# A change to a kernel

A Trainium2 kernel in Tile for eight cores. Each change is traced through the code before it is run; then its result is given, and at the end why.

## The inputs

From the reference program:

~~~python
kernel_name = 'mk_flamingo_gated_d1_seqx_r4_15d10f'
~~~

The reference program's inputs, by name, type and shape, before any split over the cores:

~~~text
x: bfloat16 [8, 100, 1024]
ctx_4096: bfloat16 [8, 361, 1024]
g_xattn: bfloat16 [1]
g_ffn: bfloat16 [1]
L0_xattn_Wq: bfloat16 [1024, 4096]
L0_xattn_Wk: bfloat16 [1024, 1024]
L0_xattn_Wv: bfloat16 [1024, 1024]
L0_xattn_Wo: bfloat16 [4096, 1024]
L0_xattn_q_norm_w: bfloat16 [128]
L0_xattn_k_norm_w: bfloat16 [128]
L0_ffn_router_w: bfloat16 [8, 1024]
L0_ffn_router_b: bfloat16 [8]
L0_ffn_A: bfloat16 [8, 16, 1024]
L0_ffn_Bm: bfloat16 [8, 1024, 16]
~~~

## The kernel

This version passes the check below.

~~~python
import math
from concourse import bass, mybir
from concourse.libnrt import (
    PhysicalAddress,
    get_dma_mask_from_physical,
    logical_to_physical_core_id,
)
BF = mybir.dt.bfloat16
F32 = mybir.dt.float32
ALU = mybir.AluOpType
AF = mybir.ActivationFunctionType
NQ = 100
NC_ = 361
NKV = NC_ + NQ
D = 1024
KT = 8
CTX = [(0, 128), (128, 128), (256, 105)]
TOK = [(0, 128), (128, 128), (256, 128), (384, 77)]
CH = 8
def input_shard_spec():
    ax = ("core_a", "core_b", "hbm")
    return {"x": (ax, None, None), "ctx_4096": (ax, None, None)}
def kernel(tc, ins, outs):
    nc = tc.nc
    x = ins["x"]
    ctx = ins["ctx_4096"]
    wq_d, wk_d, wv_d, wo_d = (ins["L0_xattn_W" + c] for c in "qkvo")
    out = outs[0]
    PSUM = bass.MemoryType.PSUM
    mm = nc.tensor.matmul
    from contextlib import ExitStack
    with ExitStack() as es:
        cst = es.enter_context(tc.tile_pool(name="cst", bufs=1))
        wrk = es.enter_context(tc.tile_pool(name="wrk", bufs=2))
        wp = es.enter_context(tc.tile_pool(name="wp", bufs=12))
        ps = es.enter_context(tc.tile_pool(name="ps", bufs=8, space=PSUM))
        def pt(shape, dt=F32, name="pt"):
            return ps.tile(shape, dt, tag="ps", name=name)
        ctx_sb = cst.tile([128, 3, D], BF, name="ctx_sb")
        x_sb = cst.tile([NQ, D], BF, name="x_sb")
        def wtile(name):
            return wp.tile([128, 4096], BF, tag="w", name=name)
        wk_r = wk_d[:, :].rearrange("(k p) n -> p k n", p=128)
        wv_r = wv_d[:, :].rearrange("(k p) n -> p k n", p=128)
        wq_r = wq_d[:, :].rearrange("(k p) n -> p k n", p=128)
        wo_r = wo_d[:, :].rearrange("(g j p) n -> g p j n", g=8, j=4)
        wk, wv, wq, wo = [], [], [], []
        for h in range(2):
            wk.append(wtile(f"wk{h}")[:].rearrange("p (k n) -> p k n", k=KT))
        def load_wk(eng, h, a, b):
            eng.dma_start(wk[h][:, a:b], wk_r[:, a:b, h * 512 : h * 512 + 512])
        for t, (s, n) in enumerate(CTX):
            (nc.scalar if t == 1 else nc.sync).dma_start(ctx_sb[:n, t], ctx[0, s : s + n, :])
        load_wk(nc.scalar, 0, 0, 2)
        nc.sync.dma_start(x_sb[:], x[0])
        nc.scalar.preload_act_table_set("natural_log_exp_and_others")
        load_wk(nc.sync, 0, 2, 4)
        load_wk(nc.sync, 0, 4, 8)
        load_wk(nc.sync, 1, 0, 4)
        load_wk(nc.sync, 1, 4, 8)
        ones = cst.tile([128, 128], BF, name="ones")
        nc.vector.memset(ones[:], 1.0)
        ident = cst.tile([128, 128], BF, name="ident")
        nc.gpsimd.affine_select(
            out=ident[:], in_=ones[:], compare_op=ALU.is_equal, fill=0.0, base=0,
            pattern=[[-1, 128]], channel_multiplier=1,
        )
        epst = cst.tile([128, 2], F32, name="epst")
        nc.vector.memset(epst[:, 0:1], 1e-5)
        nc.vector.memset(epst[:, 1:2], 128e-6)
        warm = pt([128, 128], name="warm")
        for _ in range(20):
            mm(warm[:], ones[:], ones[:], start=True, stop=True)
        qw = cst.tile([128, 1], BF, name="qw")
        kw = cst.tile([128, 1], BF, name="kw")
        gg = cst.tile([1, 2], BF, name="gg")
        rb = cst.tile([1, 8], BF, name="rb")
        nc.gpsimd.dma_start(qw[:], ins["L0_xattn_q_norm_w"][:].rearrange("(p o) -> p o", o=1))
        nc.gpsimd.dma_start(kw[:], ins["L0_xattn_k_norm_w"][:].rearrange("(p o) -> p o", o=1))
        nc.gpsimd.dma_start(gg[:, 0:1], ins["g_xattn"][:].rearrange("(p o) -> p o", o=1))
        nc.gpsimd.dma_start(gg[:, 1:2], ins["g_ffn"][:].rearrange("(p o) -> p o", o=1))
        nc.gpsimd.dma_start(rb[:], ins["L0_ffn_router_b"][:].rearrange("(p o) -> p o", p=1))
        for h in range(2):
            w = wtile(f"wv{h}")[:].rearrange("p (k n) -> p k n", k=KT)
            for a in range(0, KT, 4):
                nc.sync.dma_start(w[:, a : a + 4], wv_r[:, a : a + 4, h * 512 : h * 512 + 512])
            wv.append(w)
        a_sb = cst.tile([128, D], BF, name="a_sb")
        r_sb = cst.tile([8, D], BF, name="r_sb")
        bm_sb = cst.tile([128, 8, 128], BF, name="bm_sb")
        for g in range(8):
            w = wtile(f"wq{g}")[:].rearrange("p (k n) -> p k n", k=KT)
            nc.sync.dma_start(w, wq_r[:, :, g * 512 : g * 512 + 512])
            wq.append(w)
            if g == 1:
                nc.sync.dma_start(a_sb[:], ins["L0_ffn_A"][:, :, :].rearrange("e r d -> (e r) d"))
                nc.sync.dma_start(r_sb[:], ins["L0_ffn_router_w"][:, :])
                nc.sync.dma_start(bm_sb[:], ins["L0_ffn_Bm"][:, :, :].rearrange("e (p t) r -> p e (t r)", p=128))
        for g in range(8):
            w = wtile(f"wo{g}")[:].rearrange("p (j n) -> p j n", j=4)
            nc.sync.dma_start(w, wo_r[g])
            wo.append(w)
        def rsqrt(dst, src, n, which, scale=1.0):
            tmp = wrk.tile([n] + list(src.shape[1:]), F32, name=f"rt{which}_{src.free_size()}")
            nc.scalar.activation(tmp[:], src, AF.Ln, bias=epst[:n, which : which + 1], scale=scale)
            nc.scalar.activation(dst, tmp[:], AF.Exp, scale=-0.5)
        def row_stats(src, n, nm):
            st = wrk.tile([n, 2, 6], F32, name="st" + nm)
            for h in range(2):
                nc.vector.bn_stats(st[:, h], src[:n, h * 512 : h * 512 + 512])
            mv = wrk.tile([n, 2], F32, name="mv" + nm)
            nc.vector.bn_aggr(mv[:], st[:].rearrange("p a b -> p (a b)"))
            return mv
        region = tc.manual_schedule(engines={
            mybir.EngineType.PE, mybir.EngineType.Activation, mybir.EngineType.DVE,
        })
        es.enter_context(region)
        kvT = cst.tile([128, KT, NKV], BF, name="kvT", tag="kvT")
        def tr_block(src, n, col0):
            for hh in range(2):
                p = pt([128, 4, 128], BF, name="tp")
                for k in range(4):
                    kk = hh * 4 + k
                    nc.tensor.transpose(p[:, k, :n], src[:n, kk * 128 : kk * 128 + 128], ident[:n, :n])
                dst = kvT[:, hh * 4 : hh * 4 + 4, col0 : col0 + n]
                if hh == 0:
                    nc.vector.tensor_copy(dst, p[:, :, :n])
                else:
                    nc.scalar.copy(dst, p[:, :, :n])
        for t, (s, n) in enumerate(CTX):
            tr_block(ctx_sb[:, t], n, s)
        mv = row_stats(x_sb, NQ, "x")
        rs = wrk.tile([NQ, 1], F32, name="rs")
        rsqrt(rs[:], mv[:, 1:2], NQ, 0)
        xn = cst.tile([128, D], BF, tag="xnac", name="xn")
        nc.vector.tensor_scalar(xn[:NQ], x_sb[:], mv[:, 0:1], rs[:], ALU.subtract, ALU.mult)
        KTt = cst.tile([128, 8, NKV], BF, name="KTt")
        ksc = cst.tile([128, 4, 8], F32, name="ksc")
        ksqO = cst.tile([128, 8 * NKV + 56], BF, tag="ksqO", name="ksq")
        nc.vector.memset(ksqO[:, 8 * NKV :], 0.0)
        ksq = ksqO[:, : 8 * NKV].rearrange("p (h t) -> p h t", h=8)
        wqk = cst.tile([128, 1], F32, name="wqk")
        def kmm(pk, hb, k, lo, hi, first, last):
            for h in range(4):
                mm(pk[h][:, lo:hi], wk[hb][:, k, h * 128 : h * 128 + 128], kvT[:, k, lo:hi], start=first, stop=last)
        def kevac(pk, hb):
            for h in range(4):
                hh = hb * 4 + h
                nc.scalar.activation(ksq[:, hh], pk[h][:], AF.Square)
            for h in range(4):
                hh = hb * 4 + h
                nc.vector.tensor_scalar(KTt[:, hh], pk[h][:], wqk[:], None, ALU.mult)
        pk = [pt([128, NKV], name="pk") for _ in range(4)]
        for k in range(KT):
            kmm(pk, 0, k, 0, NC_, k == 0, False)
            if k == 5:
                tr_block(xn, NQ, NC_)
                nc.vector.tensor_scalar(wqk[:], qw[:], kw[:], math.sqrt(128.0), ALU.mult, ALU.mult)
        for k in range(KT):
            kmm(pk, 0, k, NC_, NKV, False, k == KT - 1)
        kevac(pk, 0)
        pk = [pt([128, NKV], name="pk") for _ in range(4)]
        for k in range(KT):
            kmm(pk, 1, k, 0, NKV, k == 0, k == KT - 1)
        kevac(pk, 1)
        V = cst.tile([128, 4, D], BF, name="V")
        def vproj(t):
            s, n = TOK[t]
            pv = [pt([128, 512], name="pvp") for _ in range(2)]
            for h in range(2):
                for k in range(KT):
                    mm(pv[h][:n], kvT[:, k, s : s + n], wv[h][:, k, :], start=(k == 0), stop=(k == KT - 1))
            nc.vector.tensor_copy(V[:n, t, 0:512], pv[0][:n])
            nc.scalar.copy(V[:n, t, 512:1024], pv[1][:n])
        xnT = lambda k: kvT[:, k, NC_:NKV]
        Qn = cst.tile([128, 8, 400], BF, name="Qn")
        tg = cst.tile([128, 2], F32, name="tg")
        tgh = cst.tile([128, 1], F32, name="tgh")
        qb = {}
        qsq = {}
        rq = {}
        def qproj(g, eng):
            pq = pt([128, 400], name="pq")
            for j in range(4):
                for k in range(KT):
                    mm(pq[:, j * NQ : j * NQ + NQ], wq[g][:, k, j * 128 : j * 128 + 128], xnT(k), start=(k == 0), stop=(k == KT - 1))
            qb[g] = wrk.tile([128, 400], BF, name="qb", bufs=3)
            if eng is nc.vector:
                nc.vector.tensor_copy(qb[g][:], pq[:])
            else:
                nc.scalar.copy(qb[g][:], pq[:])
        def qsquare(g):
            qsq[g] = wrk.tile([128, 400], BF, name="qsq")
            nc.vector.tensor_tensor(qsq[g][:], qb[g][:], qb[g][:], ALU.mult)
        pss = {}
        def qss(g):
            pss[g] = pt([128, 400], name="pss")
            mm(pss[g][:], ones[:], qsq[g][:], start=True, stop=True)
        def qrs(g):
            rq[g] = wrk.tile([128, 400], BF, name="rq")
            rsqrt(rq[g][:], pss[g][:], 128, 1)
        def qmul(g):
            nc.vector.tensor_tensor(Qn[:, g], qb[g][:], rq[g][:], ALU.mult)
        te = cst.tile([1, 2], F32, name="te")
        tgf = cst.tile([1, 2], F32, name="tgf")
        ones_f = cst.tile([1, 128], F32, name="ones_f")
        nc.gpsimd.memset(ones_f[:], 1.0)
        def tanh_gates():
            nc.scalar.activation(te[:], gg[:], AF.Exp, scale=2.0)
            nc.vector.tensor_scalar(te[:], te[:], 1.0, None, ALU.add)
            nc.vector.reciprocal(te[:], te[:])
            nc.vector.tensor_scalar(tgf[:], te[:], -2.0, 1.0, ALU.mult, ALU.add)
        def spread_gates():
            pg = pt([128, 2], name="pg")
            mm(pg[:], ones_f[:], tgf[:], start=True, stop=True)
            nc.vector.tensor_copy(tg[:], pg[:])
            nc.vector.tensor_scalar(tgh[:], tg[:, 1:2], 0.5, None, ALU.mult)
        vproj(0)
        kss = pt([128, 4, 8], name="kss")
        for t, (s, n) in enumerate(TOK):
            for hh in range(8):
                o = hh * NKV + s
                mm(kss[:, t, hh : hh + 1], ksqO[:, o : o + 128], ones[:, 0:1], start=True, stop=True)
        rsqrt(ksc[:], kss[:], 128, 1)
        tanh_gates()
        vproj(1)
        spread_gates()
        AR = cst.tile([128, KT, 138], BF, name="AR")
        nc.gpsimd.memset(AR[:, :, 136:138], 1.0 / D)
        BT = cst.tile([128, D], BF, name="BT")
        bmr = cst.tile([128, 8, 128], BF, name="bmr")
        rbb = cst.tile([NQ, 8], F32, name="rbb")
        ac = cst.tile([128, D], BF, tag="xnac", name="ac")
        rc = cst.tile([8, D], BF, name="rc")
        def ffn_center():
            for src, n, dst, nm in ((a_sb, 128, ac, "a"), (r_sb, 8, rc, "r")):
                m = row_stats(src, n, nm)
                nc.vector.tensor_scalar(dst[:n], src[:n], m[:, 0:1], None, ALU.subtract)
            for t in range(8):
                nc.gpsimd.tensor_copy(
                    bmr[:, t].rearrange("p (e r) -> p e r", r=16), bm_sb[:, :, t * 16 : t * 16 + 16]
                )
        def ffn_transposes():
            btv = BT[:].rearrange("q (p t) -> q t p", t=8)
            for hh in range(2):
                pa = pt([128, 4, 136], BF, name="pa")
                for k in range(4):
                    kk = hh * 4 + k
                    nc.tensor.transpose(pa[:, k, 0:128], ac[:, kk * 128 : kk * 128 + 128], ident[:])
                    nc.tensor.transpose(pa[:, k, 128:136], rc[:, kk * 128 : kk * 128 + 128], ident[:8, :8])
                nc.vector.tensor_copy(AR[:, hh * 4 : hh * 4 + 4, 0:136], pa[:])
                pb = pt([128, 4, 128], BF, name="pb")
                for k in range(4):
                    nc.tensor.transpose(pb[:, k], bmr[:, hh * 4 + k], ident[:])
                nc.scalar.mul(btv[:, hh * 4 : hh * 4 + 4, :], pb[:], tgh[:])
            pb8 = pt([NQ, 8], name="pb8")
            mm(pb8[:], ones[0:1, :NQ], rb[:], start=True, stop=True)
            nc.vector.tensor_copy(rbb[:], pb8[:])
        qproj(0, nc.scalar)
        qsquare(0)
        ffn_center()
        vproj(2)
        qss(0)
        qrs(0)
        qmul(0)
        qproj(1, nc.scalar)
        qsquare(1)
        ffn_transposes()
        qss(1)
        qrs(1)
        qmul(1)
        vproj(3)
        qproj(2, nc.scalar)
        esum = [cst.tile([128, 432], BF, name=f"esum{i}") for i in range(2)]
        for e in esum:
            nc.gpsimd.memset(e[:, 400:432], 1.0)
        rl = cst.tile([NQ, 8, 4], F32, name="rl")
        O = cst.tile([128, 8 * NKV + 56], BF, tag="ksqO", name="O")[:, :3200].rearrange("p (g n) -> p g n", g=8)
        P = {}
        po, bc, dg, pl, sc_ = {}, {}, {}, {}, {}
        def smm(g):
            sc_[g] = []
            for t, (s, n) in enumerate(TOK):
                p = pt([128, 400], name="sc")
                mm(p[:n], KTt[:, g, s : s + n], Qn[:, g], start=True, stop=True)
                sc_[g].append(p)
        def sexp(g):
            P[g] = []
            for t, (s, n) in enumerate(TOK):
                e = wrk.tile([128, 400], BF, name=f"e{t}")
                nc.scalar.activation(e[:n], sc_[g][t][:n], AF.Exp, scale=ksc[:n, t, g : g + 1])
                P[g].append(e)
        def esum_a(g):
            nc.vector.tensor_tensor(esum[g % 2][:, :400], P[g][0][:], P[g][1][:], ALU.add)
        def esum_b(g):
            n = TOK[3][1]
            nc.vector.tensor_tensor(esum[g % 2][:, :400], esum[g % 2][:, :400], P[g][2][:], ALU.add)
            nc.vector.tensor_tensor(esum[g % 2][:n, :400], esum[g % 2][:n, :400], P[g][3][:n], ALU.add)
        def plmm(g):
            pl[g] = pt([128, 4], name="pl")
            for j in range(4):
                mm(pl[g][:, j : j + 1], esum[g % 2][:, j * NQ : j * NQ + 128], ones[:, 0:1], start=True, stop=True)
        def recip(g):
            nc.vector.reciprocal(rl[:, g], pl[g][:NQ])
            dg[g] = wrk.tile([NQ, 4, NQ], BF, name="dg")
            nc.gpsimd.tensor_tensor(
                dg[g][:], ident[:NQ, :NQ].unsqueeze(1).to_broadcast([NQ, 4, NQ]),
                rl[:, g].unsqueeze(2).to_broadcast([NQ, 4, NQ]), ALU.mult,
            )
        def pvmm(g):
            po[g] = pt([128, 400], name="po")
            for t, (s, n) in enumerate(TOK):
                mm(po[g][:], V[:n, t, g * 128 : g * 128 + 128], P[g][t][:n], start=(t == 0), stop=(t == 3))
        ob = {}
        def obmul(g):
            ob[g] = wrk.tile([128, 400], BF, name="ob")
            nc.vector.tensor_scalar(ob[g][:], po[g][:], tg[:, 0:1], None, ALU.mult)
        def bcmm(g):
            bc[g] = pt([128, 400], name="bc")
            mm(bc[g][:], ones[:NQ, :], dg[g][:].rearrange("p a b -> p (a b)"), start=True, stop=True)
        def onorm(g):
            nc.vector.tensor_tensor(O[:, g], ob[g][:], bc[g][:], ALU.mult)
        HT = NQ // 2
        res = [cst.tile([HT, D], BF, name=f"res{a}") for a in range(2)]
        yT = {}
        def wostart(a):
            yT[a] = [pt([128, 4, HT], name="yT") for _ in range(2)]
            wofill(a)
        def wofill(a):
            for d in range(KT):
                mm(yT[a][d // 4][:, d % 4], x_sb[:, d * 128 : d * 128 + 128], ident[:NQ, a * HT : a * HT + HT], start=(d % 4 == 0), stop=False)
        def womm(a, g):
            for b in range(2):
                for j in range(4):
                    for d in range(4 * b, 4 * b + 4):
                        mm(yT[a][b][:, d % 4], wo[g][:, j, d * 128 : d * 128 + 128], O[:, g, j * NQ + a * HT : j * NQ + a * HT + HT], start=False, stop=(g == 7 and j == 3 and d % 4 == 3))
        for i in range(8):
            smm(i)
            sexp(i)
            if i >= 2:
                onorm(i - 2)
            if i + 2 < 8:
                qsquare(i + 2)
            if i >= 1:
                plmm(i - 1)
                recip(i - 1)
                pvmm(i - 1)
            esum_a(i)
            if i >= 1:
                obmul(i - 1)
            if i + 2 < 8:
                qss(i + 2)
                qrs(i + 2)
            if i + 3 < 8:
                qproj(i + 3, nc.scalar)
            else:
                if i == 5:
                    wostart(0)
                for g in ((0, 1), (2, 3), (4, 5))[i - 5]:
                    womm(0, g)
            esum_b(i)
            if i + 2 < 8:
                qmul(i + 2)
            if i >= 1:
                bcmm(i - 1)
        plmm(7)
        recip(7)
        onorm(6)
        pvmm(7)
        obmul(7)
        womm(0, 6)
        bcmm(7)
        onorm(7)
        cnt_f = cst.tile([NQ, 32], F32, name="cnt_f")
        cnt = cst.tile([NQ, 1], F32, name="cnt")
        cnt_b = cst.tile([NQ, 1], BF, name="cnt_b")
        flag = cst.tile([1, 1], mybir.dt.int32, name="flag")
        rlv = rl[:].rearrange("p a b -> p (a b)")
        nc.vector.tensor_scalar(cnt_f[:], rlv, 1e-20, None, ALU.is_gt)
        nc.vector.scalar_tensor_tensor(cnt_f[:], rlv, 1e20, cnt_f[:], ALU.is_lt, ALU.mult, accum_out=cnt[:])
        nc.vector.tensor_copy(cnt_b[:], cnt[:])
        pc = pt([128, 1], name="pc")
        mm(pc[:], ones[:NQ, :], cnt_b[:], start=True, stop=True)
        nc.vector.tensor_scalar(flag[:], pc[0:1], NQ * 32 - 0.5, None, ALU.is_lt)
        womm(0, 7)
        def safe_attention():
            ss = wp.tile([128, 2048], F32, tag="w", name="ss")[:, :1600].rearrange("p (t n) -> p t n", t=4)
            sb = cst.tile([128, KT, NKV], BF, tag="kvT", name="sb")[:, 0:4, 0:400]
            mxr = cst.tile([NQ, 4], F32, name="mxr")
            for g in range(8):
                smm(g)
                for t, (s, n) in enumerate(TOK):
                    nc.scalar.mul(ss[:n, t], sc_[g][t][:n], ksc[:n, t, g : g + 1])
                    nc.vector.tensor_copy(sb[:n, t], ss[:n, t])
                for j in range(4):
                    pT = pt([NQ, 512], BF, name="pT")
                    for t, (s, n) in enumerate(TOK):
                        nc.tensor.transpose(pT[:, s : s + n], sb[:n, t, j * NQ : j * NQ + NQ], ident[:n, :n])
                    nc.vector.tensor_reduce(mxr[:, j : j + 1], pT[:, :NKV], mybir.AxisListType.X, ALU.max)
                dm = wrk.tile([NQ, 4, NQ], BF, name="dg")
                nc.gpsimd.tensor_tensor(
                    dm[:], ident[:NQ, :NQ].unsqueeze(1).to_broadcast([NQ, 4, NQ]),
                    mxr[:].unsqueeze(2).to_broadcast([NQ, 4, NQ]), ALU.mult,
                )
                pm = pt([128, 400], name="pm")
                mm(pm[:], ones[:NQ, :], dm[:].rearrange("p a b -> p (a b)"), start=True, stop=True)
                P[g] = []
                for t, (s, n) in enumerate(TOK):
                    nc.vector.tensor_tensor(ss[:n, t], ss[:n, t], pm[:n], ALU.subtract)
                    e = wrk.tile([128, 400], BF, name=f"e{t}")
                    nc.scalar.activation(e[:n], ss[:n, t], AF.Exp)
                    P[g].append(e)
                esum_a(g)
                esum_b(g)
                plmm(g)
                recip(g)
                pvmm(g)
                obmul(g)
                bcmm(g)
                onorm(g)
            wofill(0)
            for g in range(8):
                womm(0, g)
        bad = nc.values_load(flag[:], min_val=0, max_val=1)
        with tc.If(bad > 0, preferred_fallthrough_block=False):
            safe_attention()
        wostart(1)
        womm(1, 0)
        hwT = [cst.tile([128, 128], BF, name=f"hwT{a}") for a in range(2)]
        yb = [cst.tile([128, 480], BF, name=f"yb{a}") for a in range(2)]
        ysq = [cst.tile([128, 480], BF, name=f"ysq{a}") for a in range(2)]
        for t in hwT:
            nc.gpsimd.memset(t[:], 0.0)
        for t in yb + ysq:
            nc.gpsimd.memset(t[:, 400:480], 0.0)
        class Half:
            def __init__(self, a):
                self.a = a
            def f(self, shape, nm, dt=F32):
                return cst.tile(shape, dt, name=f"{nm}{self.a}")
            def evac(self):
                a = self.a
                for b in range(2):
                    c = slice(b * 4 * HT, (b + 1) * 4 * HT)
                    nc.vector.tensor_copy(yb[a][:, c], yT[a][b][:].rearrange("p k t -> p (k t)"))
                    if b == 0:
                        nc.scalar.activation(ysq[a][:, c], yb[a][:, c], AF.Square)
                    else:
                        nc.vector.tensor_tensor(ysq[a][:, c], yb[a][:, c], yb[a][:, c], ALU.mult)
            def proj(self):
                a = self.a
                self.hp = hp = pt([128, HT + 10], name="hp")
                for k in range(KT):
                    mm(hp[:, 0:HT], AR[:, k, 0:128], yb[a][:, k * HT : k * HT + HT], start=(k == 0), stop=False)
                for k in range(KT):
                    mm(hp[:, HT : HT + 9], yb[a][:, k * HT : k * HT + 128], AR[:, k, 128:137], start=False, stop=(k == KT - 1))
                self.msq = pt([128, 1], name="msq")
                for k in range(KT):
                    mm(self.msq[:], ysq[a][:, k * HT : k * HT + 128], AR[:, k, 137:138], start=(k == 0), stop=(k == KT - 1))
                self.pf = [pt([128, 256], name="pf") for _ in range(4)]
                for k in range(KT):
                    mm(self.pf[k // 2][:, (k % 2) * 128 : (k % 2) * 128 + 128], yb[a][:, k * HT : k * HT + 128], ident[:], start=(k % 2 == 0), stop=False)
            def gates(self):
                n = HT
                f = self.f
                raw = self.hp[:n, HT : HT + 8]
                mean = self.hp[:n, HT + 8 : HT + 9]
                nm = f([n, 1], "nm")
                nc.vector.tensor_scalar(nm[:], mean, -1.0, None, ALU.mult)
                vb = f([n, 1], "vb")
                nc.vector.scalar_tensor_tensor(vb[:], mean, nm[:], epst[:n, 0:1], ALU.mult, ALU.add)
                ln = f([n, 1], "ln")
                nc.scalar.activation(ln[:], self.msq[:n], AF.Ln, bias=vb[:])
                r2 = f([n, 1], "r2")
                nc.scalar.activation(r2[:], ln[:], AF.Exp, scale=-0.5)
                lg = f([n, 8], "lg")
                nc.vector.scalar_tensor_tensor(lg[:], raw, r2[:], rbb[:n], ALU.mult, ALU.add)
                mx = f([n, 8], "mx")
                nc.vector.max(mx[:], lg[:])
                dl = f([n, 8], "dl")
                nc.vector.tensor_scalar(dl[:], lg[:], mx[:, 0:1], None, ALU.subtract)
                self.hT = f([128, n], "hT")
                nc.scalar.copy(self.hT[:], self.hp[:, 0:HT])
                ei = f([n, 8], "ei")
                nc.scalar.activation(ei[:], dl[:], AF.Exp)
                gt = f([n, 8], "gt")
                gs = f([n, 1], "gs")
                nc.vector.scalar_tensor_tensor(gt[:], lg[:], mx[:, 1:2], ei[:], ALU.is_ge, ALU.mult, accum_out=gs[:])
                self.gx = f([n, 8, 16], "gx", BF)
                nc.scalar.copy(self.gx[:], gt[:].unsqueeze(2).to_broadcast([n, 8, 16]))
                gr = f([n, 1], "gr")
                nc.vector.reciprocal(gr[:], gs[:])
                self.dn = f([n, n], "dn", BF)
                nc.vector.tensor_scalar(self.dn[:], ident[:n, :n], gr[:], r2[:], ALU.mult, ALU.mult)
            def gtr(self):
                n = HT
                phT = pt([128, n], name="phT")
                mm(phT[:], self.gx[:].rearrange("p e r -> p (e r)"), self.dn[:], start=True, stop=True)
                nc.vector.tensor_tensor(hwT[self.a][:, :n], self.hT[:], phT[:], ALU.mult)
            def final(self):
                for h in range(4):
                    c = slice(h * 256, h * 256 + 256)
                    mm(self.pf[h][:], hwT[self.a][:], BT[:, c], start=False, stop=True)
                    if h % 2 == 0:
                        nc.scalar.copy(res[self.a][:, c], self.pf[h][:HT])
                    else:
                        nc.vector.tensor_copy(res[self.a][:, c], self.pf[h][:HT])
        h0, h1 = Half(0), Half(1)
        h0.evac()
        womm(1, 1)
        h0.proj()
        h0.gates()
        for g in (2, 3, 4, 5):
            womm(1, g)
        h0.gtr()
        womm(1, 6)
        h0.final()
        womm(1, 7)
        h1.evac()
        h1.proj()
        h1.gates()
        h1.gtr()
        h1.final()
        gath = cst.tile([NQ, CH, D], BF, name="gath")
        POOL, SP = mybir.EngineType.Pool, mybir.EngineType.SP
        with tc.collective(replica_groups=[list(range(CH))], shared_outs=[gath[:]], sems=2) as cc:
            for arm in tc.SwitchCoreId([POOL, SP], n=512):
                me = arm.logical % CH
                base = arm.logical - me
                phys = lambda r: logical_to_physical_core_id(base + r, arm.node_id_4, trn_type="TRN2")
                dst = phys(0)
                if me == 0:
                    cc.wait_entry_barrier(synchronizes=[])
                    cnt = sum(get_dma_mask_from_physical(phys(r), dst).bit_count() for r in range(1, CH))
                    for a in range(2):
                        lo, hi = a * HT, a * HT + HT
                        nc.sync.dma_start(out[0, lo:hi], res[a][:])
                        cc.wait_inc(cc.sems[a], cnt, acquire=[gath[lo:hi]])
                        nc.sync.dma_start(out[1:CH, lo:hi].rearrange("b q d -> q b d"), gath[lo:hi, 1:CH, :])
                else:
                    pa = PhysicalAddress.from_phys(dst)
                    for a in range(2):
                        cc.remote_dma(
                            gath[a * HT : a * HT + HT, me, :], res[a][:], remote_sem=cc.sems[a],
                            pid=pa.pnc, routing_id=pa.rid,
                            dma_engine_mask=get_dma_mask_from_physical(arm.pa.phys, dst),
                        )
~~~

## The check

Each version is built for the chip and then run in the instruction-level simulator with its race detector on. The run must end, and the outputs must be finite and agree with the reference within bounds. A version can fail by a data race, a semaphore race, a deadlock, NaN or inf, wrong values, a read of memory that it has not written, or a refusal by the build. The simulator fills memory that was never written with NaN and refuses most reads of bytes that still belong to an earlier tile. Tile gives a tile its slot at its first write; tiles of one tag take their slots in the order in which the code first writes them, while other ready work may be reordered; a deadlock over slots is found when the kernel is built.

## Change 1, to the kernel above

~~~diff
--- before.py
+++ after.py
@@ -356,7 +356,7 @@
             else:
                 if i == 5:
                     wostart(0)
-                for g in ((0, 1), (2, 3), (4, 5))[i - 5]:
+                for g in ((0, 1), (2, 3), (4,))[i - 5]:
                     womm(0, g)
             esum_b(i)
             if i + 2 < 8:
@@ -367,10 +367,6 @@
         recip(7)
         onorm(6)
         pvmm(7)
-        obmul(7)
-        womm(0, 6)
-        bcmm(7)
-        onorm(7)
         cnt_f = cst.tile([NQ, 32], F32, name="cnt_f")
         cnt = cst.tile([NQ, 1], F32, name="cnt")
         cnt_b = cst.tile([NQ, 1], BF, name="cnt_b")
@@ -379,9 +375,14 @@
         nc.vector.tensor_scalar(cnt_f[:], rlv, 1e-20, None, ALU.is_gt)
         nc.vector.scalar_tensor_tensor(cnt_f[:], rlv, 1e20, cnt_f[:], ALU.is_lt, ALU.mult, accum_out=cnt[:])
         nc.vector.tensor_copy(cnt_b[:], cnt[:])
+        obmul(7)
+        womm(0, 5)
+        bcmm(7)
+        onorm(7)
         pc = pt([128, 1], name="pc")
         mm(pc[:], ones[:NQ, :], cnt_b[:], start=True, stop=True)
-        nc.vector.tensor_scalar(flag[:], pc[0:1], NQ * 32 - 0.5, None, ALU.is_lt)
+        nc.vector.tensor_scalar(flag[:], pc[0:1], NQ * 32 - 0.5, None, ALU.is_gt)
+        womm(0, 6)
         womm(0, 7)
         def safe_attention():
             ss = wp.tile([128, 2048], F32, tag="w", name="ss")[:, :1600].rearrange("p (t n) -> p t n", t=4)
@@ -421,11 +422,6 @@
             wofill(0)
             for g in range(8):
                 womm(0, g)
-        bad = nc.values_load(flag[:], min_val=0, max_val=1)
-        with tc.If(bad > 0, preferred_fallthrough_block=False):
-            safe_attention()
-        wostart(1)
-        womm(1, 0)
         hwT = [cst.tile([128, 128], BF, name=f"hwT{a}") for a in range(2)]
         yb = [cst.tile([128, 480], BF, name=f"yb{a}") for a in range(2)]
         ysq = [cst.tile([128, 480], BF, name=f"ysq{a}") for a in range(2)]
@@ -449,12 +445,12 @@
                         nc.vector.tensor_tensor(ysq[a][:, c], yb[a][:, c], yb[a][:, c], ALU.mult)
             def proj(self):
                 a = self.a
-                self.hp = hp = pt([128, HT + 10], name="hp")
+                self.hp = hp = yT[0][0][:].rearrange("p k t -> p (k t)")[:, : HT + 10]
                 for k in range(KT):
                     mm(hp[:, 0:HT], AR[:, k, 0:128], yb[a][:, k * HT : k * HT + HT], start=(k == 0), stop=False)
                 for k in range(KT):
                     mm(hp[:, HT : HT + 9], yb[a][:, k * HT : k * HT + 128], AR[:, k, 128:137], start=False, stop=(k == KT - 1))
-                self.msq = pt([128, 1], name="msq")
+                self.msq = yT[0][1][:].rearrange("p k t -> p (k t)")[:, 0:1]
                 for k in range(KT):
                     mm(self.msq[:], ysq[a][:, k * HT : k * HT + 128], AR[:, k, 137:138], start=(k == 0), stop=(k == KT - 1))
                 self.pf = [pt([128, 256], name="pf") for _ in range(4)]
@@ -494,7 +490,7 @@
                 nc.vector.tensor_scalar(self.dn[:], ident[:n, :n], gr[:], r2[:], ALU.mult, ALU.mult)
             def gtr(self):
                 n = HT
-                phT = pt([128, n], name="phT")
+                phT = yT[0][1][:, 1]
                 mm(phT[:], self.gx[:].rearrange("p e r -> p (e r)"), self.dn[:], start=True, stop=True)
                 nc.vector.tensor_tensor(hwT[self.a][:, :n], self.hT[:], phT[:], ALU.mult)
             def final(self):
@@ -505,22 +501,31 @@
                         nc.scalar.copy(res[self.a][:, c], self.pf[h][:HT])
                     else:
                         nc.vector.tensor_copy(res[self.a][:, c], self.pf[h][:HT])
-        h0, h1 = Half(0), Half(1)
-        h0.evac()
-        womm(1, 1)
-        h0.proj()
-        h0.gates()
-        for g in (2, 3, 4, 5):
-            womm(1, g)
-        h0.gtr()
-        womm(1, 6)
-        h0.final()
-        womm(1, 7)
-        h1.evac()
-        h1.proj()
-        h1.gates()
-        h1.gtr()
-        h1.final()
+        def finish_tokens():
+            wostart(1)
+            womm(1, 0)
+            h0, h1 = Half(0), Half(1)
+            h0.evac()
+            womm(1, 1)
+            h0.proj()
+            h0.gates()
+            for g in (2, 3, 4, 5):
+                womm(1, g)
+            h0.gtr()
+            womm(1, 6)
+            h0.final()
+            womm(1, 7)
+            h1.evac()
+            h1.proj()
+            h1.gates()
+            h1.gtr()
+            h1.final()
+        good = nc.values_load(flag[:], min_val=0, max_val=1)
+        with tc.If(good > 0, preferred_fallthrough_block=True) as cmp:
+            finish_tokens()
+        with cmp.Else():
+            safe_attention()
+            finish_tokens()
         gath = cst.tile([NQ, CH, D], BF, name="gath")
         POOL, SP = mybir.EngineType.Pool, mybir.EngineType.SP
         with tc.collective(replica_groups=[list(range(CH))], shared_outs=[gath[:]], sems=2) as cc:
~~~

### Trace

1. The diff, hunk by hunk.
 - Loop tail: the i=7 tuple loses g=5, so one `womm(0, 5)` leaves the loop.
 - `obmul(7)`, `bcmm(7)`, `onorm(7)` move behind the three count operations. `womm(0, 5)` joins them, and `womm(0, 6)` moves behind `flag`.
 - `flag` changes from `is_lt` to `is_gt`.
 - The old `If`, `wostart(1)` and `womm(1, 0)` are removed from their place.
 - `hp`, `msq` and `phT` stop being tiles of tag "ps" and become views of `yT[0][0]` and `yT[0][1]`.
 - The tail becomes `finish_tokens()`, traced once under `If(good > 0)` and once under `Else` after `safe_attention()`.

2. Does half 0 still receive each group once? The loop gives i=5: 0,1; i=6: 2,3; i=7: 4. After it come 5, 6, 7. Each appears once. `start` lies only in `wofill(0)`, called from `wostart(0)` at i=5, and `stop` only at g=7, the last. `O[:, 5]` is written by `onorm(5)` at i=7, `O[:, 6]` by `onorm(6)` after the loop, and `O[:, 7]` by `onorm(7)` ahead of `womm(0, 7)`. Eight groups, each read after its write.

3. Are the count operands ready earlier? `rlv` covers `rl` columns 0..31, and the last four come from `recip(7)`, which is still above `cnt_f`. Each of 100 rows counts 32 when all values are in range; 32 is exact in bf16. `pc[0:1]` is then 3200. `3200 > 3199.5` gives 1, so `good` is 1 on ordinary data. One bad value gives at most 3199, so 0. The polarity agrees with `If(good > 0)` holding the plain path and `Else` the safe one. A NaN count compares false and goes to the safe path.

4. Do the moved lines block on slots? After the loop the live "ps" tiles are `yT[0]` (2), `pl`, `po` for g=7, then `bc` and `pc`: 6 of 8 at most. `pl[7]` ends at `recip(7)`. PE order is `plmm(7)`, `pvmm(7)`, `womm(0,5)`, `bcmm(7)`, `pc`, `womm(0,6)`, `womm(0,7)`; each needs only earlier DVE, ACT or Pool work and, for `womm`, the `wo` loads (`dg[7]` needs `recip(7)`). No engine waits on a later line of another.

5. Slots inside `finish_tokens`. `yT[0]` is used in both branches, so it stays live through the pair: 2 slots. `wostart(1)` takes 2, and `pf` takes 4. Total 8 of 8. `hp`, `msq` and `phT` now take none. For `h1`, four new `pf` tiles are needed while `h0`'s four are read by `h0.final()`, which is issued earlier on PE, ACT and DVE; they drain without needing `h1`. `pc`, `po`, `bc` of g=7 are released by `flag` and `onorm(7)`, both before the branch. The demand exactly fits.

6. In `Else`, `safe_attention` runs beside `yT[0]`, 6 slots free: four `sc`, then `pT`, `pm`, `pl`, `po`, `bc`. The `sc` tiles are read into `ss` by ACT lines that come before the first `pT` in the code. On the next g, `sc` slots come back from `pT`, `pm`, `pl`, all consumed by earlier DVE lines, and `po`/`bc` by `obmul`/`onorm`. Its closing `wofill(0)` restarts `yT[0]` with `start=(d % 4 == 0)`, and the eight `womm(0, g)` follow. `finish_tokens()` then begins with 6 slots to hand out, as in step 5.

7. Does `hp` overwrite data still needed? `yT[0][0]` has 4×50 = 200 fp32 columns; `hp` is columns 0..59. `h0.evac()` copies all 200 columns to `yb[0]` on DVE, and `h0.proj()` follows: its matmuls read `yb[0]` and write a tile whose earlier reads Tile records, so they wait. The second half's input is `yT[1]`, untouched. For `h1.proj()`, column 0..59 was last read in `h0.gates()` (`raw`, `mean`, the `hT` copy). `hT` is an input of `h0.gtr()`, and the read before write is on the same tile.

8. Written bits in the shared banks. `hp` at k=0 has `start=True`; the Trainium skill's PSUM page says this clears the bits of the whole bank on the quadrants written, here all 128 partitions. Columns 50..58 then begin with a clear bit and are overwritten, not added to old `yT` sums. The k=0 product sets bits for columns 0..49 only. `msq` is one column of `yT[0][1]`, starts with `start=True` after evacuation, and accumulates k=1..7 with no other start in that bank between them. `phT` is `yT[0][1][:, 1]`, columns 50..99, with `start=True, stop=True`: it clears the bit of column 0 while leaving its data, and `msq` is complete by then.

9. Can `phT` collide in its bank with the ACT read of `msq`? `ln` reads `msq`, `r2` needs `ln`, `dn` needs `r2`, and `phT`'s matmul reads `dn`. That chain orders the bank. The DVE read of `phT` into `hwT` and `h1`'s `msq` matmul are in one tile, where Tile serializes same-bank accesses.

10. Shapes: `hp` [128, 60], outputs `[:, 0:50]` and `[:, 50:59]`; `msq` [128, 1]; `phT` [128, 50], the same sizes as the old tiles. `yb` slices end at 350+128 = 478 of 480. PE writes PSUM, DVE and ACT read it. `hwT`, `yb`, `ysq` are created and their pads zeroed before the `If`, so both branches see them written.

11. Second tracing of the `cst` names such as `vb0`, `dn1`: with `bufs=1` the `Else` copy needs the slot of the `If` copy. All uses of the first lie inside the `If`, so its release depends on nothing in `Else`; blocks are scheduled as units. Tags follow the explicit name, since `nm` and `vb` are live together in the passing code. `yT[1]` is rebound likewise. SBUF does not grow.

12. After the branches, `res[0]` and `res[1]` are fully written in either one: four 256-column copies each, rows 0..49. The collective reads them afterwards. Its semaphore lines are unaltered. `Else` follows `If` directly.

13. `ss` needs a "w" slot: 20 weight tiles over 12 slots leave the `wq4..wq7` slots free after `qproj(7)`; `wo` remains readable for `womm(1, g)` in `Else`.

14. The riskiest access is `hp` and `msq` placed over `yT[0]`, closed by `evac` copying the tiles first and by `start=True` clearing the bank. The tightest count is 8 slots of 8. How the builder balances one tag over two branches is the remaining doubt. The forecast is a pass.

Verdict before the run: it passes the check (chance of passing: 77 in 100).

### Result

The version passed the check.

## Why change 1 passed

A near version deadlocked:

~~~text
concourse.bass_interp.DeadlockException: Deadlock detected!
Tile phT_1813 (needed by I-1814, InstMatmult from kernel.py::494) is waiting for a slot of tag 'ps' of pool 'ps' (bufs=8); all of that tag's slots are held by pf_1646, pf_1647, pf_1648, pf_1649, yT_1141, yT_1142, yT_1542, yT_1543.
If the tiles on a line above must be live at the same time, raise bufs= for their tag or give some of them another tag.
Core 0, ins I-1815, InstTensorTensor from kernel.py::495 deadlocked waiting for instruction I-1814, InstMatmult from kernel.py::494 to complete in instruction I-1815
[cut]
~~~

From that version to this one:

~~~diff
--- before.py
+++ after.py
@@ -446,10 +446,10 @@
             def proj(self):
                 a = self.a
-                self.hp = hp = pt([128, HT + 10], name="hp")
+                self.hp = hp = yT[0][0][:].rearrange("p k t -> p (k t)")[:, : HT + 10]
                 for k in range(KT):
                     mm(hp[:, 0:HT], AR[:, k, 0:128], yb[a][:, k * HT : k * HT + HT], start=(k == 0), stop=False)
                 for k in range(KT):
                     mm(hp[:, HT : HT + 9], yb[a][:, k * HT : k * HT + 128], AR[:, k, 128:137], start=False, stop=(k == KT - 1))
-                self.msq = pt([128, 1], name="msq")
+                self.msq = yT[0][1][:].rearrange("p k t -> p (k t)")[:, 0:1]
                 for k in range(KT):
                     mm(self.msq[:], ysq[a][:, k * HT : k * HT + 128], AR[:, k, 137:138], start=(k == 0), stop=(k == KT - 1))
@@ -491,5 +491,5 @@
             def gtr(self):
                 n = HT
-                phT = pt([128, n], name="phT")
+                phT = yT[0][1][:, 1]
                 mm(phT[:], self.gx[:].rearrange("p e r -> p (e r)"), self.dn[:], start=True, stop=True)
                 nc.vector.tensor_tensor(hwT[self.a][:, :n], self.hT[:], phT[:], ALU.mult)
~~~

The tightest place is tag "ps" with `bufs=8` inside `finish_tokens()`. There `yT[0]` (2), `yT[1]` (2) and `pf` (4) are live together: `yT[1]` is still being filled by `womm(1, g)` and the `pf` groups stay open until `h0.final()`. That is 8 of 8.

The near version's message lists these eight holders, four `yT` and four `pf`, while `phT` waits for a ninth slot. `pf` is released only after `h0.final()`, which needs `hwT`, which needs `phT`: a cycle. That `yT_1141` and `yT_1142` are the first half's pair, and that they stay held because they are made before the `If` and used again inside it, is likely; the message gives only names. In the kernel before the change the first pair's last use was `h0.evac()`, so its slots came back for the later tiles.

The differing lines make `hp`, `msq` and `phT` views of `yT[0]`, so no ninth slot is asked for. The reuse is sound because `evac` copies all of `yT[0]` to `yb[0]` first and `start=True` clears the bank's bits (the Trainium skill's PSUM page). `phT` clears the bits in `msq`'s bank only after `msq` is complete and read: `ln`, `r2`, `dn`, `phT`.

The rule deciding the case is the slot rule in the message.

On a chip. No chip run of this version is shown, and a pass in the simulator leaves that open.

The trace in hindsight. Step 5 decided it: 2 + 2 + 4 = 8 with `hp`, `msq` and `phT` taking none, and steps 7 to 9 close the reuse of the banks.

Step 2's groups recount correctly, and step 6's 6 free slots are right, since `yT[0]` holds 2 of 8 at the start of `safe_attention`. Step 4's list of live tiles is incomplete: it omits `bc[6]`, which `bcmm(6)` writes at i=7 and `onorm(6)` reads after the loop. That read comes ahead of `cnt_b` on DVE, so `bc[6]` is done before `pc` is written and the bound of 6 still holds. Step 5 is loose about `po[7]`: its last reader is `obmul(7)`, not `flag` or `onorm(7)`, and that too lies before the branch.

Step 14's doubt about one tag over two branches is settled for the build and simulator. The `Else` arm's values are not run on ordinary data, where the count is 3200 and `good` is 1.

To carry over. When a tail is traced into both arms of an `If` and uses a PSUM tile made before it, count that tile as held through both arms, and check that views placed over it start after its last read with a bank-clearing matmul.
